# A change to a kernel

A Trainium2 kernel in Tile. Each change is traced through the code before it is run; then its result is given, and at the end why.

## The inputs

From the reference program:

~~~python
kernel_name = 'mk_adj_preln_d1_adj_256_c98efe'
def setup_inputs(seed: int = 0):
    np.random.seed(seed)
    _w = jnp.asarray
    def _rec_inputs():
        import jax
        import jax.numpy as jnp
        _gk = jax.random.key(seed)
        x = 7.22e-05 + 1 * jax.random.normal(jax.random.fold_in(_gk, 1), (32, 512, 256), jnp.float32)
        _w = (1.0 + jnp.arange(512, dtype=jnp.float32)) ** -0.5
        _w = _w / _w.mean()
        _pij = jnp.clip(0.0625 * _w[:, None] * _w[None, :], 0.0, 1.0)
        _a = jax.random.uniform(jax.random.fold_in(_gk, 2), (32, 512, 512)) < _pij
        _a = jnp.logical_or(_a, jnp.swapaxes(_a, -1, -2))
        _a = jnp.logical_or(_a, jnp.eye(512, dtype=bool))
        _af = _a.astype(jnp.float32)
        adj = _af
        return x, adj
    x, adj = _rec_inputs()
    def _L0_gnn_setup():
        import jax, jax.numpy as jnp
        import numpy as np
        from jax import lax
        DIM = 256
        EPS = 1e-05
        def _bn(h, g, b, m, v):
            scale = g / jnp.sqrt(v + EPS)
            return h * scale[None, :, None] + (b - m * scale)[None, :, None]
        def _conv1d(h, w, pad):
            return lax.conv_general_dilated(h, w, window_strides=(1,), padding=[(pad, pad)], dimension_numbers=('NCH', 'OIH', 'NCH'))
        key = jax.random.key(seed)
        ks = jax.random.split(key, 16)
        bs, n, d = (16, 2048, DIM)
        s = 0.05
        return {'x': jax.random.normal(ks[0], (bs, n, d), jnp.float32), 'mask': jnp.ones((bs, n, n), jnp.float32), 'w_se': jax.random.normal(ks[1], (3, d), jnp.float32) * s, 'b_se': jnp.zeros((3,), jnp.float32), 'conv1_w': jax.random.normal(ks[2], (d, d, 1), jnp.float32) * s, 'bn1_g': jnp.ones((d,), jnp.float32), 'bn1_b': jnp.zeros((d,), jnp.float32), 'bn1_m': jnp.zeros((d,), jnp.float32), 'bn1_v': jnp.ones((d,), jnp.float32), 'conv2_w': jax.random.normal(ks[3], (d, d, 17), jnp.float32) * s, 'bn2_g': jnp.ones((d,), jnp.float32), 'bn2_b': jnp.zeros((d,), jnp.float32), 'bn2_m': jnp.zeros((d,), jnp.float32), 'bn2_v': jnp.ones((d,), jnp.float32), 'w_msg': jax.random.normal(ks[4], (d, d), jnp.float32) * s, 'b_msg': jnp.zeros((d,), jnp.float32), 'w_ih': jax.random.normal(ks[5], (3 * d, 2 * d), jnp.float32) * s, 'b_ih': jnp.zeros((3 * d,), jnp.float32), 'w_hh': jax.random.normal(ks[6], (3 * d, d), jnp.float32) * s, 'b_hh': jnp.zeros((3 * d,), jnp.float32)}
    _L0_gnn_all = _L0_gnn_setup()
    _L0_gnn_in = {k: v for k, v in _L0_gnn_all.items() if k in ('w_se', 'b_se', 'conv1_w', 'bn1_g', 'bn1_b', 'bn1_m', 'bn1_v', 'conv2_w', 'bn2_g', 'bn2_b', 'bn2_m', 'bn2_v', 'w_msg', 'b_msg', 'w_ih', 'b_ih', 'w_hh', 'b_hh', )}
    del _L0_gnn_all
    return {
        "x": x,
        "adj": adj,
        "L0_gnn_w_se": _L0_gnn_in["w_se"],
        "L0_gnn_b_se": _L0_gnn_in["b_se"],
        "L0_gnn_conv1_w": _L0_gnn_in["conv1_w"],
        "L0_gnn_bn1_g": _L0_gnn_in["bn1_g"],
        "L0_gnn_bn1_b": _L0_gnn_in["bn1_b"],
        "L0_gnn_bn1_m": _L0_gnn_in["bn1_m"],
        "L0_gnn_bn1_v": _L0_gnn_in["bn1_v"],
        "L0_gnn_conv2_w": _L0_gnn_in["conv2_w"],
        "L0_gnn_bn2_g": _L0_gnn_in["bn2_g"],
        "L0_gnn_bn2_b": _L0_gnn_in["bn2_b"],
        "L0_gnn_bn2_m": _L0_gnn_in["bn2_m"],
        "L0_gnn_bn2_v": _L0_gnn_in["bn2_v"],
        "L0_gnn_w_msg": _L0_gnn_in["w_msg"],
        "L0_gnn_b_msg": _L0_gnn_in["b_msg"],
        "L0_gnn_w_ih": _L0_gnn_in["w_ih"],
        "L0_gnn_b_ih": _L0_gnn_in["b_ih"],
        "L0_gnn_w_hh": _L0_gnn_in["w_hh"],
        "L0_gnn_b_hh": _L0_gnn_in["b_hh"],
    }
~~~

## The kernel

This version passes the check below. Parts that the changes do not touch are left out, as marked.

~~~python
from contextlib import ExitStack
import concourse.bass as bass
import concourse.tile as tile
from concourse import mybir
from concourse.masks import make_identity
from concourse._compat import with_exitstack
F32 = mybir.dt.float32
AF = mybir.ActivationFunctionType
ALU = mybir.AluOpType
PSUM = bass.MemoryType.PSUM
P = 128
EPS = 1e-5
# ... lines 13 to 19 left out
_COL = {}
_NCOL = 0
# ... lines 22 to 25 left out
G = 4
U = 29
Q = 18
STARTS = (0, 116, 252, 388, 523, 658, 793, 928)
NG = len(STARTS) - 1
UG = max(j - i for i, j in zip(STARTS, STARTS[1:]))
PER = (STARTS[-1] - STARTS[1]) / (NG - 1) / U
TURNED = 8
LEAD = 9
# ... lines 35 to 39 left out
def kernel_body(
# ... lines 41 to 51 left out
    w_ih: bass.AP,
    w_hh: bass.AP,
    out: bass.AP,
):
    nc = tc.nc
    B, N, D = x.shape
    NT = N // P
    ND = D // P
    NH, NZ, RV = ND * UG, 2 * ND * UG, ND * (UG + 1)
# ... lines 61 to 105 stand in the diff
            matmul(ps, lhsT, rhs, start=(i == 0), stop=(i == len(pairs) - 1))
    def bank():
        return gps.tile([P, N], F32, name="ps_g")
    LATER = []
    def later(t, f):
        LATER.append((t, f))
        LATER.sort(key=lambda e: e[0])
    def settle():
        while LATER:
# ... lines 115 to 121 stand in the diff
        STORES.append(run)
        later(t, run)
    def settle_stores():
        while STORES:
# ... lines 126 to 132 stand in the diff
    ND_ = {(b, d): dram.tile([P, N], F32, name=f"nd{b}_{d}") for b in range(B) for d in range(ND)}
    begun = told = 0
    def fetch(b, xs=None):
# ... lines 136 to 172 stand in the diff
        dve.tensor_tensor(XC[b], XC[b], HB[b], op=ALU.add)
        RES[b] = 1e9
        def relu():
            act.activation(XC[b], XC[b], AF.Relu)
            RES[b] = act.free + LAG
        later(dve.free + 0.3, relu)
    def load_sums(b, d):
# ... lines 180 to 209 stand in the diff
        sh = const.tile([P, ND], F32, name=f"{name}_shift")
        rs = front.tile([P, ND], F32, name="bn_rs", bufs=1)
        rsqrt(rs, v)
        dve.tensor_tensor(sc, g, rs, op=ALU.mult)
        t = front.tile([P, ND], F32, name="bn_t", bufs=1)
# ... lines 215 to 221 stand in the diff
        at = input_of(g)
# ... lines 223 to 231 stand in the diff
            self.masks, self.asked = {}, 0
# ... lines 233 to 241 stand in the diff
            for k in range(self.asked, min(self.asked + more, NT * B)):
                b, c = k // NT, k % NT
# ... lines 244 to 253 stand in the diff
                self.asked = k + 1
    gr = Graphs()
    def norm(b):
        xs = XS[b]
        st = front.tile([P, NT, 6], F32, name="st")
        mv = front.tile([P, NT, 2], F32, name="mv")
        rstd = front.tile([P, NT], F32, name="rstd")
        shift = front.tile([P, NT], F32, name="shift")
        step = NT // 2 if b == 0 else NT
# ... lines 263 to 269 left out
        for c0 in range(0, NT, step):
# ... lines 271 to 275 left out
            for c in range(c0, c0 + step):
                act.activation(
                    xs[:, c, :], xs[:, c, :], AF.Identity if b < TURNED else AF.Relu,
                    bias=shift[:, c : c + 1], scale=rstd[:, c : c + 1],
                )
# ... lines 281 to 287 stand in the diff
            del NORMS[b]
        return True
    def norm_t(b, d):
        xn = XS[b]
        if d == 0:
            settle_stores()
            HT[b] = front.tile([P, ND, N], F32, name="hT", bufs=2)
        ps = bank()
# ... lines 296 to 301 left out
    def conv1(g, b, o):
        hT = HT[b] if g == 0 else HR[b]
        v0, at = U * b - STARTS[g], input_of(g)
        first, last = max(0, -v0), min(U, sizes(g)[0] - v0)
        n0 = Q * first - LEAD if first else 0
        n1 = Q * last + LEAD if last < U else N
        ps = bank()
# ... lines 309 to 317 left out
        for q, v, k, n in parts:
            src = bass.AP(ps.tensor, ps.offset + n - n0, [ps.ap[0], (1, LEAD), (Q, k)])
# ... lines 320 to 328 left out
    def fives(src, n, rv, new, again=None):
        flat = src.rearrange("p q e -> p (q e)")
        def get(k, some=n):
            return src[:, k : k + 3 * some - 2 : 3, :]
# ... lines 333 to 385 left out
    WD = [dram.tile([P, 3, ND, D], F32, name=f"wd{n}") for n in range(25)]
    def taps_of(get, new, inplace):
        t = new()
        dve.scalar_tensor_tensor(t, get(1), 2.0, get(0), op0=ALU.mult, op1=ALU.add)
        dve.scalar_tensor_tensor(t, get(2), 4.0, t, op0=ALU.mult, op1=ALU.add)
# ... lines 391 to 394 left out
        dve.tensor_tensor(t, get(0), get(1), op=ALU.subtract)
        dve.tensor_tensor(t, t, get(2), op=ALU.add)
        yield t
        s = t if inplace else new()
        dve.scalar_tensor_tensor(s, get(1), 2.0, t, op0=ALU.mult, op1=ALU.add)
        yield s
    WS, W_AT = [], []
    RING = 6
# ... lines 403 to 405 left out
    def new_w():
        nonlocal taken
        taken += 1
        return cv.tile([P, ND, D], F32, name="w", bufs=RING)
    def weights_first():
# ... lines 411 to 418 left out
        for j1 in ORDER:
# ... lines 420 to 431 left out
            for j2 in ORDER:
                gg = []
                for i in range(ND):
                    gg.append(next(inner[i]))
                    yield 0.0
                yield dve.free + 0.1
                W_BASE.append(taken)
                w = [new_w(), new_w()]
                for k in range(2):
                    for i in range(ND):
# ... lines 442 to 448 stand in the diff
    def weights_again():
        for m in range(25, 25 * NG):
            W_BASE.append(taken)
            w = {}
            for k in (1,) if m % 25 == LONE else (2, 0, 1):
# ... lines 454 to 462 stand in the diff
            pass
    thirds = set()
    def third_weight(m):
        if m in thirds or m % 25 == LONE:
            return
# ... lines 468 to 474 stand in the diff
    sums_at = 0.0
    read = 0
    def sum_all(to=1e9):
        nonlocal summed_to
        while SUMS and summed_to < to:
            summed_to += 1
            SUMS.pop(0)[1]()
    def summed(g):
        nonlocal read
        y = None
        _, nh, nz, _ = sizes(g)
        def columns(name, **more):
            return cv.tile([P, NZ], F32, name=name, **more)[:, :nz]
        def add(dst, a, b, op=ALU.add):
            SUMS.append((sums_at, lambda: dve.tensor_tensor(dst, a, b, op=op)))
# ... lines 490 to 493 left out
        def more(dst, a, k, b, op=ALU.add):
# ... lines 495 to 497 left out
        def both(dst, ps):
# ... lines 499 to 501 left out
            else:
                for k, half in enumerate(ps):
                    n = half.shape[-1]
                    act.activation(dst[:, k * n : (k + 1) * n], half, AF.Copy)
                    if k == 0:
                        bank_at = act.free + LAG
# ... lines 508 to 552 left out
    EVAC, PARTS = [], []
    def batches(g):
        return range(STARTS[g] // U, (STARTS[g + 1] - 1) // U + 1)
    def evacuate():
# ... lines 557 to 560 left out
        nu, nh, _, _ = sizes(g)
        v0 = U * b - STARTS[g]
        first, last = max(0, -v0), min(U, nu - v0)
        c = o * nu + v0 + first
        ys = y.rearrange("p e f (h n) -> p (e f) h n", h=2)
        if g == 0 and b < 2:
            if o == 0:
                XC[b] = late.tile([P, ND, N], F32, name="xconv", bufs=2)
            full = N // Q
            for dst, src in (
                (XC[b][:, o, : Q * full].rearrange("p (u h k) -> p k h u", h=2, k=9), ys[:, :, :, c : c + full]),
                (XC[b][:, o, Q * full :], ys[:, : N - Q * full, 0, c + full]),
            ):
                act.activation(
# ... lines 575 to 581 stand in the diff
            part.rearrange("p (u h k) -> p k h u", h=2, k=9),
# ... lines 583 to 594 stand in the diff
    XC, XC_AT, RES, evacuated = {}, {}, {}, {}
    X2, X_AT, XD = [], [], {}
    at_product = 0
    wide = in_product = exp_waits = False
    pair = None
    freed, made, made_at, bank_at = -1, 0, 0.0, 0.0
# ... lines 601 to 603 left out
    xs = all_operands()
    def operand_some():
# ... lines 606 to 608 left out
        if len(X2) == 25 * (made - 1) and now < made_at:
            return False
        got = next(xs)
        if got is not None:
            X2.append(got)
            X_AT.append(dve.free + LAG)
            if len(X2) % 25 == 21:
                freed = len(X2) // 25
        return True
# ... lines 618 to 624 stand in the diff
    def convolution():
        nonlocal at_product, cps, wide, in_product, pair
        def product(ps, *terms, clear=(True, True)):
            for o in range(ND):
                pairs = [
                    (w[k][:, i, o * P : (o + 1) * P], t[:, at + i * (nu + 1) : at + i * (nu + 1) + nu])
                    for k, t, at in terms
# ... lines 632 to 639 left out
        done = None
        def hand():
            nonlocal done, in_product
            in_product = False
            if done is not None:
                got, done = done, None
                sums.send(got)
        for g in range(NG):
            sums = summed(g)
            next(sums)
# ... lines 650 to 656 stand in the diff
            for n in range(25):
                at_product = m = 25 * g + n
                if n == 6:
                    yield lambda: not EVAC
# ... lines 661 to 667 stand in the diff
                    third_weight(m + 1)
                for k in (m, m + 1):
                    if 25 <= k < len(X2) and k not in XD and k % 25 != LONE:
                        XD[k] = ends(X2[k], sizes(k // 25)[3])
                        X_AT[k] = dve.free + LAG
                yield max(X_AT[m], W_AT[m], bank_at if g > 0 else 0.0)
                if exp_waits:
                    yield lambda: not exp_waits
                    yield bank_at
# ... lines 677 to 701 left out
                WS[m] = X2[m] = None
                done = ps if g > 0 else [ps]
                if g > 0:
                    later(now + 0.3, hand)
                at_product = m + 1
                yield now
                if g > 0:
                    yield lambda: done is None
            hand()
# ... lines 711 to 721 stand in the diff
            for k in range(2)
        ]
    wih = whh = wsum = tsum = None
    def weight_sums():
        for k, w in enumerate((whh, wih)):
            a11, a12 = w[:, 0, :D], w[:, 1, :D]
            a21, a22 = w[:, 0, D : 2 * D], w[:, 1, D : 2 * D]
            s1, s2, s4 = (wsum[:, k, j, :] for j in range(3))
            dve.tensor_tensor(s1, a21, a22, op=ALU.add)
# ... lines 731 to 733 left out
    OPEN, NEW, NEW_DONE, NEW_B, MIXED = 0, [], [], [FIRST_FAST], [0, 0]
    UPDATED, LEFT = [0, 0], [0]
    T_AT, T_STEP = {}, {}
    sums_free = [FIRST_FAST, FIRST_FAST]
    def data_sums(b):
        step = T_STEP.get(b, 0)
# ... lines 740 to 759 left out
        ps = bank()[:, : D + 3]
# ... lines 761 to 766 left out
    def factors():
        aug, augl = gr.aug, gr.augl
# ... lines 769 to 773 left out
        dve.tensor_copy(
            gr.augr[:, :, :, :5], aug[:, :, None, :].to_broadcast([P, NT, 4, 5])
        )
    def factors_t():
        settle_stores()
        ps = bank()
        turn(ps[:, :P], gr.augl.rearrange("p c k -> p (c k)"))
        act.activation(gr.left, ps[:, :P], AF.Copy)
        ps = bank()
        for c in range(NT):
# ... lines 784 to 790 stand in the diff
        else:
            extra = pair[1]
# ... lines 793 to 803 stand in the diff
        if (b, c) not in gr.masks:
            gr.ask(NT * b + c + 1 - gr.asked)
        if b < TURNED:
            m, ps = gr.masks.pop((b, c)), bank()
            for k in range(NT):
                turn(ps[:, k * P : (k + 1) * P], m[:, k * P : (k + 1) * P])
            part = at[:, :, c * P : (c + 1) * P]
            dve.tensor_tensor(part, ps.rearrange("p (k n) -> p k n", k=NT), part, op=ALU.mult)
# ... lines 812 to 817 left out
    def gather(b, msg, at, d):
        ps = bank()
        matmul_sum(ps, [(msg[:, c, d * P : (d + 1) * P], at[:, c, :]) for c in range(NT)])
        sums = gr.right if d == 0 else at[:, 0, :]
        act.activation(sums, ps, AF.Copy)
        store_at(act.free + 0.4, ND_[b, d], sums)
    XB = x.rearrange("b (k i) d -> b i k d", i=32)
    OB = out.rearrange("b (k i) d -> b i k d", i=32)
# ... lines 826 to 832 stand in the diff
    def load_res(b, o):
        if (b, o) not in XR:
            XR[b, o] = late.tile([P, Q * U], F32, name="part", bufs=2)[:, :N]
            blocks(XR[b, o], XB[b], o)
    def begin(b):
        nonlocal begun, turning
        if b >= TURNED:
# ... lines 840 to 851 stand in the diff
            for o in range(ND):
                dve.transpose(HT[b][:, o, :], xb[:, o, :])
# ... lines 854 to 860 stand in the diff
            return
        if b == 2:
            yield lambda: told > 0
        yield lambda: b not in NORMS
# ... lines 865 to 870 stand in the diff
                if b < 2 or b >= G:
                    load(b + (G if b < 2 else 2))
            yield now
# ... lines 874 to 879 stand in the diff
            yield now
        HT.pop(b, None)
    def graph(b):
        nonlocal told, exp_waits
# ... lines 884 to 900 stand in the diff
        settle_stores()
        at = front.tile([P, NT, N], F32, name="at", bufs=1)
        if in_product:
            exp_waits = True
            yield lambda: not in_product
            yield bank_at
# ... lines 907 to 918 stand in the diff
            yield now
    def gates(b):
        nonlocal gating, OPEN
# ... lines 922 to 935 stand in the diff
            return slice(g * D + o * P, g * D + (o + 1) * P)
        def products(ps, o, g, ks, then=None, of=None, clear=True):
            sources = ((whh, 0), (wih, 0), (wih, ND))
            of = of or ks
            for k in ks:
                w, at = sources[k]
# ... lines 942 to 953 left out
        def mix_next(r, ps_n, z, o, s):
            MIXED[0] += 1
            act.activation(
                r[:, s], ps_n[:, s], AF.Tanh,
                bias=vec[:, _COL["b_ih"] + 2 * ND + o : _COL["b_ih"] + 2 * ND + o + 1],
# ... lines 959 to 981 left out
        def mix_ahead(z, o):
            load_res(b, o)
            y = XR[b, o]
            zh = late.tile([P, Q * U], F32, name="part", bufs=2)[:, :N]
            turned = late.tile([P, N], F32, name="o_sb", bufs=1)
            dve.scalar_tensor_tensor(zh, z, 1.0, hT[:, o, :], op0=ALU.add, op1=ALU.mult)
            dve.tensor_scalar(z, z, -0.5, 0.5, op0=ALU.mult, op1=ALU.add)
            dve.transpose(turned, zh)
            dve.scalar_tensor_tensor(y, turned, 0.5, y, op0=ALU.mult, op1=ALU.add)
        def store(y, o, s):
            for g in range(P // 32):
                at = slice(32 * g, 32 * g + 32)
# ... lines 994 to 1006 stand in the diff
            yield now
            hidden, at, then, last = NEW_DONE[0]
            hidden()
            if at() == 0.0:
                settle()
                hidden()
            yield at()
# ... lines 1014 to 1264 left out
        for n, some in sorted(first, key=lambda e: e[0]):
# ... lines 1266 to 1273 left out
        for _ in range(3):
# ... lines 1275 to 1294 left out
    def all_begins():
        for b in range(G, B):
            yield lambda: b in XS and not rows_wait
            yield from begin(b)
    rows_wait = turning = False
    def all_rows():
        nonlocal rows_wait
        for b in range(G):
            yield from begin(b)
            yield act.free + LAG
            yield from rows(0, b)
        for g in range(1, NG):
            for b in batches(g):
                yield lambda: (
                    freed >= g - 1 and begun > b and not turning and at_product >= 25 * g - 4
                )
# ... lines 1311 to 1319 stand in the diff
                rows_wait = b + 1 in HR
    def all_gates():
        yield lambda: late is not None
        for b in range(B):
            yield from gates(b)
    streams = {
        "rows": (all_rows(), 1e9, -2.0),
# ... lines 1327 to 1330 left out
    }
    clock = {name: at for name, (_, _, at) in streams.items()}
# ... lines 1333 to 1338 stand in the diff
        NORM_AT[0] = next(NORMS[0], -1.0)
        if NORM_AT[0] < 0.0:
# ... lines 1341 to 1353 stand in the diff
    NORM_AT[0] = act.free + LAG
    load(1)
    spare = cv.tile([P, 9 * NZ], F32, name="y")
# ... lines 1357 to 1369 stand in the diff
        able = [k for k in names if ready[k] <= now]
        if not able:
# ... lines 1372 to 1374 left out
            if waits % 4 == 3 and not HB:
# ... lines 1376 to 1393 left out
_OUT = ((32, 512, 256), "float32")
# ... lines 1395 to 1399 left out
def kernel(**inputs):
# ... lines 1401 to 1405 left out
    given = {k: _np.asarray(v) for k, v in inputs.items()}
# ... lines 1407 to 1422 left out
    for name, a in sent.items():
        a = _np.ascontiguousarray(a)
        arrays[f"in_{name}_dram"] = a
        args.append(nc.dram_tensor(f"in_{name}_dram", a.shape, _mybir.dt.from_np(a.dtype), kind="ExternalInput").ap())
    shape, dtype = _OUT
    args.append(nc.dram_tensor("out_0_dram", shape, _mybir.dt.from_np(_np.dtype(dtype)), kind="ExternalOutput").ap())
# ... lines 1429 to 1432 left out
~~~

## The check

Each version is built for the chip and then run in the instruction-level simulator with its race detector on. The run must end, and the outputs must be finite and agree with the reference within bounds. A version can fail by a data race, a semaphore race, a deadlock, NaN or inf, wrong values, a read of memory that it has not written, or a refusal by the build. The simulator fills memory that was never written with NaN and refuses most reads of bytes that still belong to an earlier tile. Tile gives a tile its slot at its first write; tiles of one tag take their slots in the order in which the code first writes them, while other ready work may be reordered; a deadlock over slots is found when the kernel is built.

## Change 1, to the kernel above

~~~diff
--- before.py
+++ after.py
@@ -61,45 +61,157 @@
     def sizes(g):
         nu = STARTS[g + 1] - STARTS[g]
         return nu, ND * nu, 2 * ND * nu, ND * (nu + 1)
-    const = ctx.enter_context(tc.tile_pool(name="const", bufs=1))
-    front = ctx.enter_context(tc.tile_pool(name="front", bufs=2))
-    cv = ctx.enter_context(tc.tile_pool(name="cv", bufs=1))
-    dram = ctx.enter_context(tc.tile_pool(name="dram", bufs=1, space=bass.MemoryType.DRAM))
-    acc = ctx.enter_context(tc.tile_pool(name="acc", bufs=3, space=PSUM))
-    gps = ctx.enter_context(tc.tile_pool(name="gps", bufs=3, space=PSUM))
+    now = 0.0
+    LAG = 0.17
+    BUSY = 0.5
+    HAND = 0.04
+    MADE, BORN = {}, {}
+    def region(a):
+        step = a.ap[0][0]
+        size = 1 + sum((c - 1) * s for s, c in a.ap[1:])
+        if a.tensor.name in ON_DRAM or step == 0:
+            return 0, 1, a.offset, a.offset + size + step * (a.ap[0][1] - 1)
+        p, f = divmod(a.offset, step)
+        return p, p + a.ap[0][1], f, f + size
+    def met(name, r):
+        for k, end in MADE.get(name, {}).items():
+            if k[0] < r[1] and r[0] < k[1] and k[2] < r[3] and r[2] < k[3]:
+                yield k, end
+    def released(name):
+        return max([BORN.get(name, 0.0), *MADE.get(name, {}).values()])
+    def done(*tiles):
+        at = 0.0
+        for a in tiles:
+            for k, end in met(a.tensor.name, region(a)):
+                if k[4]:
+                    at = max(at, end + HAND)
+        return at
+    def after(who, outs, ins):
+        at = 0.0
+        for a in ins:
+            for k, end in met(a.tensor.name, region(a)):
+                if k[4]:
+                    at = max(at, end if k[5] == who else end + HAND)
+        for a in outs:
+            at = max(at, BORN.get(a.tensor.name, 0.0))
+            for k, end in met(a.tensor.name, region(a)):
+                if k[5] != who:
+                    at = max(at, end + HAND)
+        return at
+    def note(who, outs, ins, end):
+        for a in ins:
+            MADE.setdefault(a.tensor.name, {})[(*region(a), False, who)] = end
+        for a in outs:
+            r, known = region(a), MADE.setdefault(a.tensor.name, {})
+            for k, _ in list(met(a.tensor.name, r)):
+                if r[0] <= k[0] and k[1] <= r[1] and r[2] <= k[2] and k[3] <= r[3]:
+                    del known[k]
+            known[(*r, True, who)] = end
+    class Pool:
+        def __init__(self, pool, bufs, on_dram=False):
+            self.pool, self.bufs, self.on_dram, self.rings = pool, bufs, on_dram, {}
+            self.made, self.born = [], 0.0
+        def tile(self, shape, dtype, **more):
+            t = self.pool.tile(shape, dtype, **more)
+            self.made.append(t.tensor.name)
+            BORN[t.tensor.name] = self.born
+            if self.on_dram:
+                ON_DRAM.add(t.tensor.name)
+            elif "name" in more:
+                ring = self.rings.setdefault(more["name"], [])
+                n = more.get("bufs", self.bufs)
+                if len(ring) >= n:
+                    BORN[t.tensor.name] = released(ring[-n]) + HAND
+                ring.append(t.tensor.name)
+            return t
+        def over(self):
+            return max(map(released, self.made)) + HAND
+        def free(self, name, bufs=None):
+            ring, n = self.rings.get(name, []), bufs or self.bufs
+            return released(ring[-n]) + HAND if len(ring) >= n else 0.0
+    ON_DRAM = set()
+    def pool_of(where, name, bufs, **more):
+        pool = where.enter_context(tc.tile_pool(name=name, bufs=bufs, **more))
+        return Pool(pool, bufs, more.get("space") == bass.MemoryType.DRAM)
+    const = pool_of(ctx, "const", 1)
+    front = pool_of(ctx, "front", 2)
+    cv = pool_of(ctx, "cv", 1)
+    dram = pool_of(ctx, "dram", 1, space=bass.MemoryType.DRAM)
+    acc = pool_of(ctx, "acc", 3, space=PSUM)
+    gps = pool_of(ctx, "gps", 3, space=PSUM)
     first_ctx = ExitStack()
-    cps = first_ctx.enter_context(tc.tile_pool(name="cps", bufs=2, space=PSUM))
+    cps = pool_of(first_ctx, "cps", 2, space=PSUM)
     ctx.enter_context(tc.manual_schedule())
     late = None
-    now = 5.0
-    LAG = 0.6
     def elements(t):
         n = 1
         for k in t.shape[1:]:
             n *= k
         return n
+    FLOW, LANES = [], {}
     class Engine:
-        def __init__(self, engine, fixed, each):
-            self.engine, self.fixed, self.each, self.free = engine, fixed, each, 0.0
-        def behind(self, other):
-            self.free = max(self.free, other.free + 0.1)
-        def __getattr__(self, name):
+        def __init__(self, name, engine, fixed, each, tail):
+            self.name, self.engine, self.free = name, engine, 0.9
+            self.fixed, self.each, self.tail = fixed, each, tail
+        def dma_start(self, dst, src, **more):
+            run = 4 * min(dst.ap[-1][1], src.ap[-1][1])
+            name = "P" if self.name == "POOL" else "H"
+            lanes = LANES.setdefault(name, [0.0] * 8)
+            at = max(self.free, after("DMA", [dst], [src]), lanes[0])
+            if name == "P":
+                issue = 1.1 if run < 512 else 0.78 if run == 1024 else 0.55
+            else:
+                issue = 0.53 if run < 512 else 0.43 if run == 1024 else 0.37
+            self.free = at + issue
+            rate = 150e3 if run < 512 else 330e3
+            flow = (self.free + 1.85, 4 * elements(dst) * dst.shape[0] / rate)
+            FLOW.append(flow)
+            FLOW.sort()
+            del FLOW[:-96]
+            end = 0.0
+            for arrives, cost in FLOW:
+                end = max(end, arrives) + cost
+                if (arrives, cost) == flow:
+                    break
+            lanes.pop(0)
+            lanes.append(end)
+            note("DMA", [dst], [src], end)
+            self.engine.dma_start(dst, src, **more)
+            return end
+        def __getattr__(self, op):
             def issue(*tiles, **more):
-                size = max(elements(t) for t in tiles if hasattr(t, "shape"))
-                self.free = max(self.free, now) + self.fixed + self.each * size
-                getattr(self.engine, name)(*tiles, **more)
+                some = [t for t in tiles if hasattr(t, "ap")]
+                given = [v for k, v in more.items() if k in ("bias", "scale") and hasattr(v, "ap")]
+                at = max(self.free, after(self.name, some[:1], some[1:] + given))
+                wide = some[0].ap[-1][0] > 8 and self.name == "ACT"
+                each = self.each * (2.2 if wide else 1.0)
+                fixed = 0.13 if op == "memset" else self.fixed
+                self.free = at + fixed + each * max(elements(t) for t in some) + 0.1 * len(given)
+                note(self.name, some[:1], some[1:] + given, self.free + self.tail)
+                getattr(self.engine, op)(*tiles, **more)
             return issue
-    dve, act = Engine(nc.vector, 0.12, 0.00108), Engine(nc.scalar, 0.16, 0.0009)
+    dve, act = Engine("DVE", nc.vector, 0.066, 0.00106, 0.085), Engine("ACT", nc.scalar, 0.05, 0.00087, 0.12)
+    pool, sp = Engine("POOL", nc.gpsimd, 1.1, 0.0003, 0.0), Engine("SP", nc.sync, 0.0, 0.0, 0.0)
+    narrow = False
+    def on_pe(out, ins, took):
+        nonlocal now
+        now = max(now, after("PE", [out], ins)) + took
+        note("PE", [out], ins, now + 0.163)
     def matmul(ps, lhsT, rhs, **more):
-        nonlocal now
-        now += max(0.223, 0.005 + elements(ps) / 600.0)
+        nonlocal narrow
+        few = lhsT.shape[0] < 32
+        on_pe(ps, [lhsT, rhs], (0.2675 if few else max(0.2145, 0.005 + elements(ps) / 600.0)) + 0.1 * (few != narrow))
+        narrow = few
         nc.tensor.matmul(ps, lhsT, rhs, **more)
     def turn(ps, a):
-        nonlocal now
-        now += 0.11
+        nonlocal narrow
+        on_pe(ps, [a], 0.11 + 0.1 * narrow)
+        narrow = False
         nc.tensor.transpose(ps, a, ident)
     def keep_warm(n):
+        nonlocal now
         for _ in range(n):
+            now += 0.11
             nc.tensor.transpose(unused[:, :P], ident, ident)
     def matmul_sum(ps, pairs):
         for i, (lhsT, rhs) in enumerate(pairs):
@@ -115,7 +227,7 @@
             LATER.pop(0)[1]()
     STORES = []
     def store_at(t, dst, src):
-        todo = [lambda: nc.gpsimd.dma_start(dst, src)]
+        todo = [lambda: pool.dma_start(dst, src)]
         def run():
             if todo:
                 todo.pop()()
@@ -126,7 +238,6 @@
             STORES.pop(0)()
     XS, HT, HB, HR, HR_AT, HG, XN, XR = {}, {}, {}, {}, {}, {}, {}, {}
     NORMS, NORM_AT = {}, {}
-    ARRIVES = (0.0, 7.0, 11.0, 13.0)
     HD = {b: dram.tile([P, ND, N], F32, name=f"hd{b}") for b in range(B)}
     XD_ = {b: dram.tile([N, D], F32, name=f"xd{b}") for b in range(TURNED, B)}
     CD = {b: dram.tile([P, ND, N], F32, name=f"cd{b}") for b in range(B)}
@@ -136,37 +247,37 @@
         XS[b] = front.tile([P, NT, D], F32, name="x_sb", bufs=2) if xs is None else xs
         step = NT // 2 if b == 0 else NT
         for c in range(0, NT, step):
-            nc.sync.dma_start(
+            sp.dma_start(
                 XS[b][:, c : c + step], x[b].rearrange("(c p) d -> p c d", p=P)[:, c : c + step]
             )
     def load(b, xs=None):
         if b not in XS:
             fetch(b, xs)
         NORMS[b] = norm(b)
-        NORM_AT[b] = max(now + 7.0, 50.0) if b >= G else ARRIVES[b]
+        NORM_AT[b] = done(XS[b])
     def load_row(b):
         if b not in HR:
             settle_stores()
             HR[b] = front.tile([P, ND, N], F32, name="hT", bufs=2)
-            nc.sync.dma_start(HR[b], HD[b])
-            HR_AT[b] = now + 8.0
+            sp.dma_start(HR[b], HD[b])
+            HR_AT[b] = done(HR[b])
     def load_graph(b):
         if b < B and b not in HG and begun > b:
             settle_stores()
             HG[b] = front.tile([P, ND, N], F32, name="hTg", bufs=1)
-            nc.sync.dma_start(HG[b], HD[b])
+            sp.dma_start(HG[b], HD[b])
     def load_gates(b):
         if b >= B or b in HB:
             return
         settle_stores()
         HB[b] = late.tile([P, ND, N], F32, name="hTb", bufs=2)
-        nc.sync.dma_start(HB[b], HD[b])
-        HB_AT[b] = now + 8.0
+        sp.dma_start(HB[b], HD[b])
+        HB_AT[b] = done(HB[b])
     def load_conv(b):
         if b < B and b not in XC and evacuated.get(b, 1e9) <= now:
             XC[b] = late.tile([P, ND, N], F32, name="xconv", bufs=2)
-            nc.sync.dma_start(XC[b], CD[b])
-            XC_AT[b] = now + 7.0
+            sp.dma_start(XC[b], CD[b])
+            XC_AT[b] = done(XC[b])
     def residual(b):
         if b not in XC or b in RES or now < max(XC_AT.get(b, 1e9), HB_AT.get(b, 1e9)):
             return
@@ -180,30 +291,30 @@
         if b < B and (b, d) not in XN:
             settle_stores()
             XN[b, d] = late.tile([P, N], F32, name="xnb", bufs=2)
-            nc.sync.dma_start(XN[b, d], ND_[b, d])
-            XN_AT[b] = now + 6.0
+            sp.dma_start(XN[b, d], ND_[b, d])
+            XN_AT[b] = max(XN_AT.get(b, 0.0), done(XN[b, d]))
     fetch(0)
     fetch(1)
-    vec = const.tile([P, _NCOL], F32)
-    nc.sync.dma_start(vec, vecs)
-    w1 = const.tile([P, ND, D], F32)
-    nc.sync.dma_start(w1, conv1_w)
+    vec = const.tile([P, _NCOL], F32, name="vec")
+    sp.dma_start(vec, vecs)
+    w1 = const.tile([P, ND, D], F32, name="w1")
+    sp.dma_start(w1, conv1_w)
     prep_ctx = ExitStack()
-    prep = prep_ctx.enter_context(tc.tile_pool(name="prep", bufs=1))
-    wraw = prep.tile([P, ND, 2, 3, 3, D], F32)
-    nc.gpsimd.memset(wraw[:, :, 0, 0, 0, :], 0.0)
+    prep = pool_of(prep_ctx, "prep", 1)
+    wraw = prep.tile([P, ND, 2, 3, 3, D], F32, name="wraw")
+    pool.memset(wraw[:, :, 0, 0, 0, :], 0.0)
     wflat = wraw.rearrange("p i a b c o -> p i (a b c) o")
-    wmsg = const.tile([P, ND, D + 3], F32)
-    bmsg = const.tile([P, D + 3], F32)
-    ident = const.tile([P, P], F32)
+    wmsg = const.tile([P, ND, D + 3], F32, name="wmsg")
+    bmsg = const.tile([P, D + 3], F32, name="bmsg")
+    ident = const.tile([P, P], F32, name="ident")
     make_identity(nc, ident)
-    mhalf = const.tile([P, 4], F32)
-    nc.gpsimd.memset(mhalf, -0.5)
+    mhalf = const.tile([P, 4], F32, name="mhalf")
+    pool.memset(mhalf, -0.5)
     def rsqrt(dst, var):
         n = dst.shape[-1]
         t = front.tile([P, 4], F32, name="veps")
         dve.tensor_scalar(t[:, :n], var, EPS, None, op0=ALU.add)
-        nc.gpsimd.tensor_tensor(dst, t[:, :n], mhalf[:, :n], op=ALU.pow)
+        pool.tensor_tensor(dst, t[:, :n], mhalf[:, :n], op=ALU.pow)
     def bn_affine(name):
         g, bb, m, v = (vec[:, _COL[f"{name}_{k}"] : _COL[f"{name}_{k}"] + ND] for k in "gbmv")
         sc = const.tile([P, ND], F32, name=f"{name}_scale")
@@ -215,7 +326,7 @@
         dve.tensor_tensor(t, m, sc, op=ALU.mult)
         dve.tensor_tensor(sh, bb, t, op=ALU.subtract)
         return sc, sh
-    h1 = const.tile([P, Q * RV], F32)
+    h1 = const.tile([P, Q * RV], F32, name="h1")
     def input_of(g):
         return h1[:, : Q * sizes(g)[3]].rearrange("p (q i v) -> p q i v", q=Q, i=ND)
     def zeros(g):
@@ -223,9 +334,9 @@
         for b in range(B + 1):
             v = U * b - STARTS[g]
             if 0 <= v <= sizes(g)[0]:
-                nc.gpsimd.memset(at[:, : Q if v == sizes(g)[0] else LEAD, :, v : v + 1], 0.0)
+                pool.memset(at[:, : Q if v == sizes(g)[0] else LEAD, :, v : v + 1], 0.0)
                 if v > 0:
-                    nc.gpsimd.memset(at[:, Q - 1 : Q, :, v - 1 : v], 0.0)
+                    pool.memset(at[:, Q - 1 : Q, :, v - 1 : v], 0.0)
     zeros(0)
     class Graphs:
         def __init__(self):
@@ -233,9 +344,9 @@
             self.aug = front.tile([P, NT, 5], F32, name="aug", bufs=1)
             self.augr = front.tile([P, NT, 4, 32], F32, name="augr", bufs=1)
             self.augl = front.tile([P, NT, 32], F32, name="augl", bufs=1)
-            nc.gpsimd.memset(self.aug, 1.0)
-            nc.gpsimd.memset(self.augr, 0.0)
-            nc.gpsimd.memset(self.augl, -1.0)
+            pool.memset(self.aug, 1.0)
+            pool.memset(self.augr, 0.0)
+            pool.memset(self.augl, -1.0)
             self.left = front.tile([P, P], F32, name="left", bufs=1)
             self.right = front.tile([P, N], F32, name="right", bufs=1)
         def ask(self, more):
@@ -244,10 +355,10 @@
                 m = self.masks[b, c] = front.tile([P, N], F32, name="m_sb", bufs=4)
                 rows = adj[b].rearrange("(k i) m -> i k m", i=32)
                 if b < TURNED:
-                    nc.sync.dma_start(m, adj[b, c * P : (c + 1) * P, :])
+                    sp.dma_start(m, adj[b, c * P : (c + 1) * P, :])
                 for g in range(P // 32 if b >= TURNED else 0):
                     at = c * P + 32 * g
-                    nc.sync.dma_start(
+                    sp.dma_start(
                         m[32 * g : 32 * g + 32, :].rearrange("i (k j) -> i k j", j=32),
                         rows[:, :, at : at + 32],
                     )
@@ -281,7 +392,7 @@
                 if c % 2:
                     yield act.free + LAG
     def norm_some(b):
-        if now < NORM_AT[b]:
+        if now < NORM_AT[b] or act.free > now + BUSY:
             return False
         NORM_AT[b] = next(NORMS[b], NORM_AT[b])
         if NORMS[b].gi_frame is None:
@@ -442,7 +553,7 @@
                         act.activation(
                             w[k][:, i, :], gg[i][:, k, :], AF.Copy, scale=GSCALE[j1] * GSCALE[j2]
                         )
-                    nc.scalar.dma_start(WD[len(WS)][:, k], w[k])
+                    act.dma_start(WD[len(WS)][:, k], w[k])
                 WS.append(w)
                 W_AT.append(act.free + LAG)
                 yield 0.0
@@ -454,9 +565,9 @@
                 yield
                 w[k] = new_w()
                 if k < 2 or m >= 50:
-                    nc.sync.dma_start(w[k], WD[m % 25][:, k])
+                    sp.dma_start(w[k], WD[m % 25][:, k])
             WS.append(w)
-            W_AT.append(now + 7.0)
+            W_AT.append(done(*(w.values() if isinstance(w, dict) else [w])))
     again = weights_again()
     def load_weights(done):
         while len(WS) >= 25 and taken < done + RING and next(again, 0) is None:
@@ -468,7 +579,7 @@
         thirds.add(m)
         w = WS[m]
         dve.tensor_tensor(w[2], w[0], w[1], op=ALU.add)
-        later(dve.free + 0.4, lambda: nc.gpsimd.dma_start(WD[m % 25][:, 2], w[2]))
+        later(dve.free + 0.4, lambda: pool.dma_start(WD[m % 25][:, 2], w[2]))
         W_AT[m] = dve.free + LAG
     SUMS = []
     summed_to = 0
@@ -575,7 +686,7 @@
                     dst, src, AF.Identity, bias=bn2_sh[:, o : o + 1], scale=bn2_sc[:, o : o + 1]
                 )
             if o == ND - 1:
-                evacuated[b] = XC_AT[b] = act.free + 0.7 + LAG
+                evacuated[b] = XC_AT[b] = act.free + LAG
             return True
         part = late.tile([P, Q * U], F32, name="part", bufs=2)[:, : Q * (last - first)]
         act.activation(
@@ -583,12 +694,14 @@
             ys[:, :, :, c : c + last - first],
             AF.Identity, bias=bn2_sh[:, o : o + 1], scale=bn2_sc[:, o : o + 1],
         )
-        act.free += 0.7
-        PARTS.append(act.free + 5.0)
+        PARTS.append(1e9)
+        mine = len(PARTS) - 1
         n0, n1 = Q * first, min(Q * last, N)
-        later(act.free + 0.4, lambda: nc.gpsimd.dma_start(CD[b][:, o, n0:n1], part[:, : n1 - n0]))
-        if o == ND - 1 and last == U:
-            evacuated[b] = PARTS[-1]
+        def leaves():
+            PARTS[mine] = pool.dma_start(CD[b][:, o, n0:n1], part[:, : n1 - n0])
+            if o == ND - 1 and last == U:
+                evacuated[b] = PARTS[mine]
+        later(act.free + 0.2, leaves)
         return True
     AHEAD, SOON = 3, -1
     HB_AT, XN_AT, gating = {}, {}, 0
@@ -618,7 +731,7 @@
     prepare, prepare_at = weights_first(), 26.0
     def prepare_some():
         nonlocal prepare_at
-        if len(WS) >= 25 or len(WS) >= at_product + 3 or now < prepare_at:
+        if len(WS) >= 25 or len(WS) >= at_product + 3 or now < prepare_at or act.free > now + BUSY:
             return False
         prepare_at = next(prepare)
         return True
@@ -650,7 +763,7 @@
             nu, nh, nz, rv = sizes(g)
             if g == 1:
                 first_ctx.close()
-                cps = ctx.enter_context(tc.tile_pool(name="cps2", bufs=1, space=PSUM))
+                cps = pool_of(ctx, "cps2", 1, space=PSUM)
                 pair = [cps.tile([P, N], F32, name=f"ps_c{k}") for k in range(2)]
                 matmul(pair[1][:, :NH], ident, h1[:, :NH], start=True, stop=True)
                 wide = True
@@ -661,7 +774,7 @@
                 load_weights(W_BASE[m] if m < len(W_BASE) else taken)
                 if m == 24:
                     yield lambda: len(WS) >= 25
-                if late is None and len(WS) >= 25:
+                if late is None and len(WS) >= 25 and prep.over() <= now + 1.0:
                     late_pools()
                 yield lambda: len(X2) > m and len(WS) > m
                 if 25 <= m + 1 < 50 and W_AT[m + 1] <= now:
@@ -711,11 +824,12 @@
     def late_pools():
         nonlocal late, wih, whh, wsum, tsum
         prep_ctx.close()
-        late = ctx.enter_context(tc.tile_pool(name="late", bufs=1))
+        late = pool_of(ctx, "late", 1)
+        late.born = prep.over()
         whh = late.tile([P, ND, 3 * D], F32, name="whh")
         wih = late.tile([P, 2 * ND, 3 * D], F32, name="wih")
-        nc.sync.dma_start(whh, w_hh)
-        nc.sync.dma_start(wih, w_ih)
+        sp.dma_start(whh, w_hh)
+        sp.dma_start(wih, w_ih)
         wsum = late.tile([P, 2, 3, D], F32, name="wsum")
         tsum = [
             [late.tile([P, n, HALF], F32, name=f"t{k}_{j}") for j, n in enumerate((2, 1, 1))]
@@ -784,7 +898,7 @@
             turn(ps[:, c * P : (c + 1) * P], gr.augr[:, c].rearrange("p r k -> p (r k)"))
         act.activation(gr.right, ps, AF.Copy)
     def kernel_exp(at):
-        nonlocal now, bank_at, exp_waits
+        nonlocal exp_waits
         exp_waits = False
         if not wide:
             extra = acc.tile([P, N], F32, name="ps_acc")
@@ -793,11 +907,10 @@
         pss = [extra, bank(), bank(), bank()]
         for c in range(NT):
             k = slice(32 * c, 32 * c + 5)
-            nc.tensor.matmul(
+            matmul(
                 pss[c], gr.left[k, :], gr.right[k, :], start=True, stop=True,
                 tile_position=(32 * c, 0),
             )
-        now += 1.15
         for c in range(NT):
             act.activation(at[:, c, :], pss[c], AF.Exp)
     def masked(b, at, c):
@@ -826,7 +939,7 @@
     def blocks(t, rows, o):
         for g in range(P // 32):
             at = o * P + 32 * g
-            nc.sync.dma_start(
+            sp.dma_start(
                 t[32 * g : 32 * g + 32, :].rearrange("i (k j) -> i k j", j=32),
                 rows[:, :, at : at + 32],
             )
@@ -840,12 +953,12 @@
             yield lambda: b not in NORMS
             yield NORM_AT[b]
             xs = XS.pop(b)
-            nc.gpsimd.dma_start(XD_[b].rearrange("(c p) d -> p c d", p=P), xs)
-            yield now + 7.0
+            pool.dma_start(XD_[b].rearrange("(c p) d -> p c d", p=P), xs)
+            yield done(XD_[b])
             xb = xs.rearrange("p c d -> p (c d)").rearrange("p (o n) -> p o n", o=ND)
             for o in range(ND):
                 blocks(xb[:, o, :], XD_[b].rearrange("(k i) d -> i k d", i=32), o)
-            yield now + 8.0
+            yield max(done(xb), front.free("hT", 2))
             settle_stores()
             HT[b] = front.tile([P, ND, N], F32, name="hT", bufs=2)
             turning = True
@@ -854,7 +967,7 @@
                 if o < ND - 1:
                     yield dve.free
             yield dve.free + 0.4
-            nc.gpsimd.dma_start(HD[b], HT[b])
+            pool.dma_start(HD[b], HT[b])
             begun, turning = b + 1, False
             if b + 2 < B:
                 later(now + 2.0, lambda: load(b + 2))
@@ -865,6 +978,7 @@
         yield NORM_AT[b]
         turning = True
         for d in range(ND):
+            yield gps.free("ps_g")
             norm_t(b, d)
             if d == ND - 1:
                 begun, turning = b + 1, False
@@ -874,6 +988,7 @@
     def rows(g, b):
         nonlocal made, made_at
         for o in range(ND):
+            yield gps.free("ps_g")
             conv1(g, b, o)
             if o == ND - 1 and b == batches(g)[-1]:
                 made, made_at = g + 1, act.free + LAG
@@ -884,17 +999,16 @@
         yield lambda: begun > b
         if b == 0:
             HG[0] = HT[0]
-            yield act.free + LAG
         elif b not in HG:
             load_graph(b)
-            yield now + 9.0
+        yield done(HG[b])
         msg = front.tile([P, NT, D], F32, name="msg", bufs=1)
         for c in range(NT):
+            yield gps.free("ps_g")
             messages(b, msg, c)
-            yield now
         told = b + 1
         factors()
-        yield dve.free + LAG
+        yield max(dve.free + LAG, gps.free("ps_g"))
         load_graph(b + 1)
         factors_t()
         yield act.free + LAG
@@ -907,12 +1021,15 @@
         kernel_exp(at)
         yield act.free + 0.3
         for n in range(NT):
+            if (b, n) in gr.masks:
+                yield max(done(gr.masks[b, n]), gps.free("ps_g") if b < TURNED else 0.0)
             masked(b, at, n)
             if n < NT - 1:
                 yield dve.free - 0.2
         settle()
         yield dve.free + LAG
         for d in range(ND):
+            yield gps.free("ps_g")
             gather(b, msg, at, d)
             if d == 0 and b >= TURNED:
                 gr.ask(1)
@@ -922,14 +1039,13 @@
         load_gates(b)
         gating = b
         if b < B - 1:
-            nc.sync.dma_start(out[b], x[b])
+            sp.dma_start(out[b], x[b])
         else:
-            nc.sync.dma_start(out[b][:, :P], x[b][:, :P])
+            sp.dma_start(out[b][:, :P], x[b][:, :P])
         if not NEW:
             load_sums(b, 0)
             load_sums(b, 1)
-        if b == 0:
-            yield now + 8.0
+        yield HB_AT[b]
         hT = HB[b]
         x_in = []
         def cols(o, g):
@@ -994,13 +1110,13 @@
                 dst = OB[b][:, s.start // 32 : s.stop // 32, o * P + 32 * g : o * P + 32 * g + 32]
                 src = y[at, s].rearrange("i (k j) -> i k j", j=32)
                 if is_last(o):
-                    (nc.scalar if g % 2 else nc.sync).dma_start(dst, src)
+                    (act if g % 2 else sp).dma_start(dst, src)
                 else:
-                    nc.gpsimd.dma_start(dst, src, accum_op=ALU.add)
+                    pool.dma_start(dst, src, accum_op=ALU.add)
         fast = FIRST_FAST <= b < B - PLAIN
         if b == B - PLAIN:
             for w, at in ((whh, w_hh), (wih, w_ih)):
-                nc.sync.dma_start(w[:, 0, D : 2 * D], at[:, 0, D : 2 * D])
+                sp.dma_start(w[:, 0, D : 2 * D], at[:, 0, D : 2 * D])
         def some_new(n):
             if not NEW:
                 return
@@ -1311,9 +1427,10 @@
                 if b == batches(g)[0]:
                     zeros(g)
                 rows_wait = True
+                yield front.free("hT", 2) - 0.5
                 load_row(b)
                 if b + 1 in batches(g) and b + 1 < begun:
-                    later(now + 2.5, lambda b=b: load_row(b + 1))
+                    later(max(now + 2.5, front.free("hT", 2) - 0.5), lambda b=b: load_row(b + 1))
                 yield HR_AT[b]
                 yield from rows(g, b)
                 del HR[b]
@@ -1333,6 +1450,7 @@
     ready = {name: 0.0 for name in streams}
     hold = {name: None for name in streams}
     unused, waits = acc.tile([P, N], F32, name="ps_acc"), 0
+    now = max(5.0, done(ident))
     keep_warm(16)
     load(0)
     while 0 in NORMS:
@@ -1341,13 +1459,13 @@
             del NORMS[0]
     bn1_sc, bn1_sh = bn_affine("bn1")
     bn2_sc, bn2_sh = bn_affine("bn2")
-    brz = const.tile([P, 2 * ND], F32)
+    brz = const.tile([P, 2 * ND], F32, name="brz")
     dve.tensor_tensor(
         brz, vec[:, _COL["b_ih"] : _COL["b_ih"] + 2 * ND], vec[:, _COL["b_hh"] : _COL["b_hh"] + 2 * ND],
         op=ALU.add,
     )
     dve.tensor_scalar(brz, brz, 0.5, None, op0=ALU.mult)
-    bn = const.tile([P, ND], F32)
+    bn = const.tile([P, ND], F32, name="bn")
     dve.tensor_scalar(
         bn, vec[:, _COL["b_hh"] + 2 * ND : _COL["b_hh"] + 3 * ND], 0.5, None, op0=ALU.mult
     )
@@ -1357,13 +1475,13 @@
     for b in (2, 3):
         at = (b - 2) * NT * D
         load(b, spare[:, at : at + NT * D].rearrange("p (c d) -> p c d", d=D))
-    nc.sync.dma_start(wmsg[:, :, :D], w_msg)
-    nc.sync.dma_start(wmsg[:, :, D:], w_se)
-    nc.sync.dma_start(bmsg[:, :D], b_msg.to_broadcast([P, D]))
-    nc.sync.dma_start(bmsg[:, D:], b_se.rearrange("k o -> o k").to_broadcast([P, 3]))
+    sp.dma_start(wmsg[:, :, :D], w_msg)
+    sp.dma_start(wmsg[:, :, D:], w_se)
+    sp.dma_start(bmsg[:, :D], b_msg.to_broadcast([P, D]))
+    sp.dma_start(bmsg[:, D:], b_se.rearrange("k o -> o k").to_broadcast([P, 3]))
     for c in range(ND):
         for k0, k1 in ((0, 9), (9, TAPS)):
-            nc.sync.dma_start(wflat[:, c, k0 + 1 : k1 + 1, :], conv2_w[:, c, k0:k1, :])
+            sp.dma_start(wflat[:, c, k0 + 1 : k1 + 1, :], conv2_w[:, c, k0:k1, :])
     gr.ask(4)
     while streams:
         names = [k for k in streams if hold[k] is None or hold[k]()]
~~~

### Trace

1. Inventory, in diff order.
- Hunk 1: pools are wrapped in `Pool`; a clock model is added (`MADE`, `BORN`, `after`, `done`); `Engine` gains `dma_start`, plus `pool` and `sp`; `matmul`/`turn`/`keep_warm` advance `now`.
- `store_at`, `fetch`, `load`, `load_row`, `load_graph`, `load_gates`, `load_conv`, `load_sums`: DMAs go through the wrappers; fixed arrival times become `done(...)`.
- `vec`, `w1`, `wraw`, `wmsg`, `bmsg`, `ident`, `mhalf`, `h1`, later `brz`, `bn`: explicit names.
- `zeros`, `Graphs`, `rsqrt`: GpSimd operations through `pool`.
- `norm_some`, `prepare_some`: an `act.free > now + BUSY` test.
- Weights: `act.dma_start` to `WD`, `done` in `W_AT`, `pool.dma_start` for the third weight.
- `evacuate`: `PARTS` holds 1e9 until `leaves()` runs.
- `convolution`/`late_pools`: `cps2` is wrapped; opening `late` also needs `prep.over()`.
- `kernel_exp`: four row-tiled matmuls use the wrapper.
- `begin`, `rows`, `graph`, `gates`, `all_rows`: new yields on `gps.free`, `front.free`, `done`.
- Tail: `now = max(5.0, done(ident))`, `sp` DMAs.

2. Names. `Pool.tile` runs `t = self.pool.tile(shape, dtype, **more)`. A default tag comes from the variable name, so an unnamed call would get tag `t`, and several in `const` with `bufs=1` would share one slot. Every previously unnamed tile printed (`vec`, `w1`, `wraw`, `wmsg`, `bmsg`, `ident`, `mhalf`, `h1`, `brz`, `bn`) now passes a name equal to its variable, so tags and shapes stay. `name`, `bufs` and `tag` keywords are forwarded. Calls inside left-out lines cannot be checked.

3. Python scoping. Does `done = None` inside `convolution` shadow the helper there? It does, but the printed lines of `convolution` call no helper `done`. `weights_again`, `load` and `graph` are outside it and see the outer function. `load_weights(done)` only compares a number. `kernel_exp` drops `now` and `bank_at` from `nonlocal`; its full printed body assigns neither. `matmul` declares `nonlocal narrow`, and `on_pe` and `keep_warm` declare `nonlocal now`. The engine `pool` coexists with the local `pool` in `pool_of` and with the `Pool.__init__` parameter.

4. `region` on each kind of operand. It uses `.ap`, `.offset`, `.tensor`; `conv1` already uses `ps.tensor`, `ps.offset`, `ps.ap[0]` on a tile. For `b_msg.to_broadcast([P, D])` the partition step is 0, so the `step == 0` arm avoids `divmod` by zero. For `gr.left[32:37, :]`, step 128 and offset 32*128 give p=32, f=0. For memsets, `some` holds the one tile, so `some[0]` exists. The immediates in `tensor_scalar(t, var, EPS, None, ...)` have no `ap` and are skipped. The removed `behind` appears in no printed line.

5. DMA wrapper. `self.engine.dma_start(dst, src, **more)` runs on the same engines as before: `sp` is sync, `act` is scalar, `pool` is gpsimd. `accum_op=ALU.add` stays on `pool`; the Trainium skill ties accumulating DMA to the GpSimd queue, which this satisfies. `FLOW` and `LANES` only yield numbers: with 97 entries the oldest is deleted, and if that is the new one the loop merely ends without `break`. No semaphore is written by hand, so dependencies are still tracked from each access.

6. Operand legality. `pool.tensor_tensor(dst, t, mhalf, op=ALU.pow)` is the old instruction on SBUF. The `kernel_exp` matmuls keep K=5, `tile_position=(32*c, 0)` and four distinct tiles: `extra` and three `bank()`. The Trainium skill warns that different row tiles may not write one PSUM bank at once; four tiles mean four banks. `gps` has three slots and `acc` or `pair[1]` gives the fourth. No yield stands inside the function.

7. Can `evacuate` use `late` while it is None? `late_pools()` is now skipped if `prep.over() > now + 1.0`. Take m=24: the stream waits for `len(WS) >= 25`, then tests. Suppose the last activations end at act.free = now+1.5; with tail 0.12 and HAND 0.04, over would be now+1.66, and the call is skipped. The stream then yields `max(X_AT[24], W_AT[24], ...)` with `W_AT` = act.free + 0.17, more than act.free + 0.16. So by m=25 the clock has passed that bound. Between m=24's `hand()` and the test at m=25 stand only `summed(1)`, `next(sums)`, the `cps2` setup, `n == 0` and `load_weights`, with no yield. The call therefore happens before another stream can evacuate. `all_gates` has `yield lambda: late is not None`.

8. `PARTS` at 1e9. Could an evacuation wait for ever? `leaves` is queued at `act.free + 0.2`, replaces the entry with a finite end, and only then sets `evacuated[b]`. Its variables `mine`, `part`, `n0`, `n1` are local to each call, so two evacuations do not mix. For o=0 then o=1 the times rise, so `LATER` keeps their order, and `load_conv` cannot read `CD[b]` before both stores are emitted. The reader of `PARTS` is in left-out lines; the old entries also required the clock to advance.

9. `hT` slots (two). In `all_rows`, `yield front.free("hT", 2) - 0.5` stands between `rows_wait = True` and `load_row(b)`. A `begin(b')` already under way may write HT[b'] in that window. Then the two live tiles are HT[b'] and HR[b], the same pair as when the order was reversed, since HR[b-1] has had its reads emitted. The deferred `load_row(b + 1)` is queued for `now + 2.5` or later, though `settle()` can run it sooner, while for b' >= `TURNED` HT[b'] needs two transposes and +0.4 before its store to `HD[b']`. That is tight but normally enough; the Trainium skill does not say how a tie would be resolved. HG[0] aliases HT[0], and `HT.pop` removes only the dictionary entry.

10. Other yields. `graph`: after the hold `begun > b`, `load_graph(b)` fills `HG[b]` before `done(HG[b])`. The mask yield tests membership before indexing. `gates`: `load_gates(b)` sets `HB_AT[b]` with `HB[b]`, so `yield HB_AT[b]` has its key. `load_sums` accumulates with `XN_AT.get(b, 0.0)`. `begin`: `done(XD_[b])` and `done(xb)` follow their DMAs.

11. Earlier norms. `NORM_AT[b] = done(XS[b])` drops the floor of 50 for b>=4. Could three norms hold the two `rstd` slots? The picker among `NORMS` is left out, so this cannot be decided; `x_sb` itself has two slots, which bounds how many later inputs are loaded.

12. Weighing. Nothing printed removes a dependency or changes arithmetic; the edits move emission times. The riskiest new access is `load_row` after its new yield, covered by the two-slot count in step 9 and by `not turning` in the hold. A slot deadlock from altered emission order is the leading alternative, followed by a Python error in unseen lines. The forecast is a pass.

Verdict before the run: it passes the check (chance of passing: 70 in 100).

### Result

The version passed the check. It also gave the right result on a Trainium2 chip.

## Why change 1 passed

A near version deadlocked:

~~~text
DeadlockException: Deadlock detected!
Tile t_236 (needed by I-237, InstDMACopy from kernel.py::173) is waiting for a slot of tag 't' (without tag= or offset=, a tile's tag is its name) of pool 'const' (bufs=1); all of that tag's slots are held by t_234.
If the tiles on a line above must be live at the same time, raise bufs= for their tag or give some of them another tag.
  line 1539, in kernel: with _tile.TileContext(nc) as tc:
~~~

From that version to this one (the hunks that bear on the fault; 9 others are left out):

~~~diff
--- before.py
+++ after.py
@@ -289,18 +296,18 @@
     fetch(0)
     fetch(1)
-    vec = const.tile([P, _NCOL], F32)
+    vec = const.tile([P, _NCOL], F32, name="vec")
     sp.dma_start(vec, vecs)
-    w1 = const.tile([P, ND, D], F32)
+    w1 = const.tile([P, ND, D], F32, name="w1")
     sp.dma_start(w1, conv1_w)
     prep_ctx = ExitStack()
     prep = pool_of(prep_ctx, "prep", 1)
-    wraw = prep.tile([P, ND, 2, 3, 3, D], F32)
+    wraw = prep.tile([P, ND, 2, 3, 3, D], F32, name="wraw")
     pool.memset(wraw[:, :, 0, 0, 0, :], 0.0)
     wflat = wraw.rearrange("p i a b c o -> p i (a b c) o")
-    wmsg = const.tile([P, ND, D + 3], F32)
-    bmsg = const.tile([P, D + 3], F32)
-    ident = const.tile([P, P], F32)
+    wmsg = const.tile([P, ND, D + 3], F32, name="wmsg")
+    bmsg = const.tile([P, D + 3], F32, name="bmsg")
+    ident = const.tile([P, P], F32, name="ident")
     make_identity(nc, ident)
-    mhalf = const.tile([P, 4], F32)
+    mhalf = const.tile([P, 4], F32, name="mhalf")
     pool.memset(mhalf, -0.5)
     def rsqrt(dst, var):
@@ -320,5 +327,5 @@
         dve.tensor_tensor(sh, bb, t, op=ALU.subtract)
         return sc, sh
-    h1 = const.tile([P, Q * RV], F32)
+    h1 = const.tile([P, Q * RV], F32, name="h1")
     def input_of(g):
         return h1[:, : Q * sizes(g)[3]].rearrange("p (q i v) -> p q i v", q=Q, i=ND)
@@ -1452,5 +1460,5 @@
     bn1_sc, bn1_sh = bn_affine("bn1")
     bn2_sc, bn2_sh = bn_affine("bn2")
-    brz = const.tile([P, 2 * ND], F32)
+    brz = const.tile([P, 2 * ND], F32, name="brz")
     dve.tensor_tensor(
         brz, vec[:, _COL["b_ih"] : _COL["b_ih"] + 2 * ND], vec[:, _COL["b_hh"] : _COL["b_hh"] + 2 * ND],
@@ -1458,5 +1466,5 @@
     )
     dve.tensor_scalar(brz, brz, 0.5, None, op0=ALU.mult)
-    bn = const.tile([P, ND], F32)
+    bn = const.tile([P, ND], F32, name="bn")
     dve.tensor_scalar(
         bn, vec[:, _COL["b_hh"] + 2 * ND : _COL["b_hh"] + 3 * ND], 0.5, None, op0=ALU.mult
~~~

The easiest place to break is `t = self.pool.tile(shape, dtype, **more)`. A tile's default tag is the variable it is assigned to, and the wrapper's variable is `t`. `const` has `bufs=1`, so every unnamed `const` tile would compete for one slot, although `vec`, `w1`, `ident` and `h1` must be live together.

This version names them: `name="vec"`, `name="w1"`, and likewise `wmsg`, `bmsg`, `ident`, `mhalf`, `h1`, `brz` and `bn`. Each therefore has its own tag and slot. In the kernel before the change no name was needed, because the pool was called directly and the default tags were already `vec`, `w1` and so on.

The near version has the wrapper without these names. Its message says `t_236`, needed by I-237, an `InstDMACopy`, waits for tag `'t'` of pool `'const' (bufs=1)`, held by `t_234`. The first two tiles written in `const` are `vec` and `w1`, both by DMA, so `t_234` is likely `vec` and `t_236` likely `w1`. `vec` is still read later, by `bn_affine` and `brz`, and `brz` is itself an unnamed `const` tile there, first written after `w1` by the instruction that reads `vec`, so the slot cannot pass to `w1`. `wraw` was unnamed too, but it is in `prep`, another pool. The message states that, without `tag=` or `offset=`, a tile's tag is its name. The near version's other differences are not printed here, and their separate effect is not run.

The trace in hindsight. Step 2 decided it: it derived tag `t`, the shared single slot in `const`, and the names that prevent it, which is what the near version's message shows. Step 12 is false where it says the `load_row` access is covered "by `not turning` in the hold": that hold is tested before the new `yield front.free("hT", 2) - 0.5`, so it does not guard the window after it. Step 12 also called this the riskiest access and did not mention the tags. The result settles for this build the doubts resting on left-out lines: other unnamed tiles (step 2), the reader of `PARTS` (step 8) and the picker among `NORMS` (step 11). Step 9's "tight but normally enough" was a guess; the pass shows only that the emitted order built and ran.

To carry over. When tile allocation moves into a wrapper, check that each call passes a name or tag. The default tag becomes the wrapper's variable, and in a pool with `bufs=1` tiles that must live together would then share one slot.
